# A change to a kernel

A Trainium2 kernel in raw Bass. Each change is traced through the code before it is run; then its result is given, and at the end why.

## The inputs

The reference program's inputs, by name, type and shape:

~~~text
L0_attn_Z_in: float32 [4, 256, 256]
L0_attn_A_l: float32 [32, 32]
L0_attn_r_l: float32 [1]
L0_attn_B_l: float32 [32, 32]
L0_attn_C_l: float32 [32, 32]
L0_ffn_rn_pre1: float32 [256]
L0_ffn_rn_pre2: float32 [256]
L0_ffn_rn_post1: float32 [256]
L0_ffn_rn_post2: float32 [256]
L0_ffn_rn_post: float32 [256]
L0_ffn_w_gate: float32 [256, 1024]
L0_ffn_w_up: float32 [256, 1024]
L0_ffn_w_down: float32 [1024, 256]
L0_ffn_router_w: float32 [256, 8]
L0_ffn_router_scale: float32 [256]
L0_ffn_per_expert_scale: float32 [8]
L0_ffn_we_gate: float32 [8, 256, 128]
L0_ffn_we_up: float32 [8, 256, 128]
L0_ffn_we_down: float32 [8, 128, 256]
L1_attn_w_dkv: float32 [128, 256]
L1_attn_w_q: float32 [256, 256]
L1_attn_w_uk: float32 [256, 128]
L1_attn_w_uv: float32 [256, 128]
L1_attn_w_o: float32 [256, 256]
L1_ffn_wg: float32 [256, 8]
L1_ffn_w1: float32 [8, 128, 256]
L1_ffn_w2: float32 [8, 256, 128]
~~~

## The kernel

This version passes the check below. Parts that the changes do not touch are left out, as marked.

~~~python
from collections import namedtuple
from contextlib import ExitStack
import concourse.bass as bass
from concourse import mybir
F32 = mybir.dt.float32
F32R = mybir.dt.float32r
U32 = mybir.dt.uint32
ALU = mybir.AluOpType
ACT = mybir.ActivationFunctionType
AX = mybir.AxisListType
P = 128
D = 256
TOKENS = 1024
TILES = TOKENS // P
BT = 4
BLK = BT * P
KC = D // P
E = 8
J0 = 8
U0 = J0 + E
U1 = E
LN_EPS = 1e-5
RMS_EPS = 1e-6
ROOT = float(D) ** -0.5
SA = 32
HEADS = 16
HD = D // HEADS
SLOT = 32
SEQ = 256
LAG = 2
STAGES = ["ffn0", "attn0", "ffn0", "ffn1", "attn1", "ffn1"]
NORMS = [(0, 0), (0, 1), (1, 0), (2, 0), (1, 1), (2, 1), (3, 0), (3, 1), (4, 0), (4, 1), (5, 0), (5, 1)]
HOSTED = (1, 2)
BY_ACT = 7
WA = 2 * D + 2 * P + D + D + 2 * D
W_Q, W_C, W_K, W_V, W_O = 0, 2 * D, 3 * D, 4 * D, 5 * D
PAIRS = HEADS // 2
PAIR = 2 * HD
K_ROWS = 3 * PAIR
ONE_COL = K_ROWS + 4
GROUP = 4
TURN = 6
SUM = 12
OUT_STEPS = (27, 29, 32, 34, 36, 38)
V_STEPS = (27, 44)
LN_STEPS = (57, 61)
Z_STEP = 66
HALF = PAIRS // 2
SLOTS = 8
AHEAD = 6
STACKED = 16 * 9
Stage = namedtuple("Stage", "s kind p gap k before after d0 d1")
FAR = 3.0e38
NA = 3
N_SETUP = 6
def program(nc, x_in, w0, w1, wr, pre, posts, att0, r0, ident_in, cap_in, iota_in, wa, rows_in, zeros_in, bias_in, split_out, out,
            stages=STAGES):
    with ExitStack() as ctx:
        def sb(name, shape, dt=F32):
            return ctx.enter_context(nc.sbuf_tensor(name, shape, dt))
        def sem(name):
            return ctx.enter_context(nc.semaphore(name))
        ps = ctx.enter_context(nc.psum_tensor("ps", [P, 8, 512], F32))
        x = sb("x", [P, TILES, D])
        z2 = sb("z", [P, 2, BT, D])
        zh = sb("zh", [P, KC, BLK], F32R)
        zl = sb("zl", [P, KC, BLK], F32R)
        w1_h = sb("w1_h", [P, E, 2 * D], F32R)
        w1_l = sb("w1_l", [P, E, 2 * D], F32R)
        NST = 2
# ... lines 71 to 121 left out
        with ExitStack() as first:
            def sb0(name, shape, dt=F32R):
                return first.enter_context(nc.sbuf_tensor(name, shape, dt))
# ... lines 125 to 130 left out
        bias = sb("bias", [P, 3 * P])
# ... lines 132 to 136 left out
        qs = sb("qs", [P, SLOTS, SEQ], F32R)
        ks = sb("ks", [P, SLOTS, 2, SEQ], F32R)
# ... lines 139 to 150 left out
        nmin = sb("nmin", [P, 2, 4, 2])
# ... lines 152 to 215 left out
        sel_in_s = sem("attn1_consts_loaded")
# ... lines 217 to 219 left out
        pair_s = sem("k_pair_ready")
        q_pair_s = sem("q_pair_ready")
# ... lines 222 to 234 left out
        kh_s = sem("k_hi")
        kl_s = sem("k_lo")
        v_ps = sem("v_in_psum")
        v_s = sem("v_ready")
        s_ps = sem("scores_in_psum")
        sm_s = sem("scores_biased")
# ... lines 241 to 257 left out
        yt_s = sem("attn1_tile_added")
# ... lines 259 to 273 left out
        def zt_count(p):
            return sum(1 for st in plan for b in range(2) if norm(st, b) <= p)
        def norm(st, b):
            return st.p + b * st.gap
        def last_norm(p):
            return max(i for i in range(p) if NORMS[i][1] == NORMS[p][1])
        def hosted(fb):
            return fb - 1 if fb in HOSTED else None
        def units(st, b, kind):
            return {"ffn0": U0, "ffn1": U1}[kind] * ({"ffn0": st.d0, "ffn1": st.d1}[kind] + b * (st.kind == kind))
        def before(st, b):
            return st.kind if b else st.before
        attn1_p = [st.p for st in plan if st.kind == "attn1"][0]
        blocks_before_attn1 = [st.d1 for st in plan if st.kind == "attn1"][0] if "attn1" in stages else 0
        def prepare_at(st, b):
            return 5 if b == 0 else 4
        last_ffn0 = max(st.s for st in plan if st.kind == "ffn0")
        WL = 4
        TK = 11
        PV_BANK = 5
        MISC_BANK, OUT_BANK = 6, 7
        def q_bank(b, m):
            return (3, 7 if b else 0)[m]
        def c_bank(b):
            return 2
        def k_bank(b, m):
            return ((1, MISC_BANK), (MISC_BANK, 4))[b][m]
        def v_bank(n):
            return MISC_BANK if n >= 2 else 2 + n
        def head(hd):
            return hd // 2 % SLOTS, hd % 2
        def score_bank(hd):
            return hd % 2
        def turned_bank(hd):
            return 3 + hd % 2
        def out_bank(n, t):
            return PV_BANK if t and n == 3 else OUT_BANK
        @block.sync
        def _(sp):
            def load_x(b):
                sp.dma_start(x[:, BT * b:BT * (b + 1), :],
                             x_in[BLK * b:BLK * (b + 1), :].rearrange("(t p) d -> p t d", p=P)).then_inc(x_in_s[b], 16)
            def store(lo, hi):
                sp.dma_start(out[P * lo:P * hi, :].rearrange("(t p) d -> p t d", p=P), x[:, lo:hi, :]).then_inc(out_s, 16)
            def write(b, m, kind):
                hi, lo, hi_s, lo_s = ((qh, ql, qh_s, ql_s), (kh, kl, kh_s, kl_s))[kind]
                sp.wait_ge(hi_s, 2 * b + m + 1)
                sp.wait_ge(lo_s, 2 * b + m + 1)
                for i, src in enumerate((hi, lo)):
                    sp.dma_start(split_out[kind, i, b, P * m:P * (m + 1), :], src[:, m, :].bitcast(F32))\
                      .then_inc(written_s[kind][m], 16)
            def read(h):
                n, m, i = h // 2, h % 2, h % 2
                b, cols, rows = n // 2, slice(n % 2 * SEQ, (n % 2 + 1) * SEQ), slice(P * m, P * (m + 1))
                if h >= 2:
                    sp.wait_ge(pair_s, HALF * (h - 1))
                    sp.wait_ge(q_pair_s, HALF * (h - 1))
                sp.wait_ge(written_s[0][m], 32 * (b + 1))
                for part, hl in enumerate((0, 1, 0)):
                    sp.dma_start(q_raw[PAIR * part:PAIR * (part + 1), i, :, :],
                                 split_out[0, hl, b, rows, cols].rearrange("(a r) q -> r a q", r=PAIR))\
                      .then_inc(stack_s[i], 16)
                sp.wait_ge(written_s[1][m], 32 * (b + 1))
                for part, hl in enumerate((0, 0, 1)):
                    src = split_out[1, hl, b, rows, cols].rearrange("(a e r) q -> e r a q", e=2, r=HD)
                    for e in range(2):
                        r = PAIR * part + HD * e
# ... lines 341 to 349 left out
            if "attn1" in stages:
                for b in range(2):
                    sp.wait_ge(x_s[b], last_ffn0 + 1)
                sp.dma_start(wa_raw, wa).then_inc(wa_s, 16)
                sp.dma_start(bias[:, :], bias_in).then_inc(sel_in_s, 16)
                sp.dma_start(rows_raw, rows_in).then_inc(sel_in_s, 16)
                sp.dma_start(k_raw[0:K_ROWS, :, :, :, :].rearrange("p i a e q -> p (i a e q)"),
                             zeros_in.partition_broadcast(K_ROWS)).then_inc(zero_s, 16)
                sp.wait_ge(zero_s, 16)
                for m, kind in ((0, 0), (0, 1), (1, 1), (1, 0)):
# ... lines 360 to 374 left out
        def _(pool):
# ... lines 376 to 380 left out
            def ln_scale(p):
# ... lines 382 to 389 left out
                if p:
                    pool.wait_ge(zs_s, p)
                nc.gpsimd.tensor_scalar(zs_e[:, :], mv[:, :, 1], mul, add, ALU.mult, ALU.add).then_inc(zse_s, 1)
                pool.wait_ge(zse_s, p + 1)
                if p:
# ... lines 395 to 398 left out
                if p >= BY_ACT:
                    pool.wait_ge(mean_n_s, p - BY_ACT + 1)
                    pool.wait_ge(zs_s, p + 1)
                    nc.gpsimd.tensor_tensor(shift_z[:, :], mean_n[:, :], zs[:, :], ALU.mult).then_inc(shift_z_s, 1)
            def rms(i, squares, ready, fb, mul, add):
                pool.wait_ge(squares, fb + 1)
                nc.gpsimd.tensor_scalar(ssq_e[:, i, :], ssq[:, i, :], mul, add, ALU.mult, ALU.add).then_inc(rms_e_s, 1)
                state["rms"] += 1
                pool.wait_ge(rms_e_s, state["rms"])
                nc.gpsimd.tensor_tensor(rinv[:, i, :], ssq_e[:, i, :], half[:, :], ALU.pow).then_inc(ready, 1)
            def moe_rms(fb):
                rms(1, msq_s, rm_s, fb, 1.0 / D, RMS_EPS)
            def sum_rms(fb):
                rms(2, csq_s, rc_s, fb, 4.0 / D, 4.0 * RMS_EPS)
# ... lines 413 to 434 left out
            def mask(hd):
                pool.wait_ge(exp_s, hd + 1)
                both = pbt[:, hd // 4 % 2, hd % 4, 0:2 * P].rearrange("p (c q) -> p c q", c=2)
                nc.gpsimd.affine_select(both, both, pattern=[[0, 2], [1, P]], compare_op=ALU.is_ge, fill=0.0, base=0,
                                        channel_multiplier=-1).then_inc(cap_s, 1)
            def round_pair(gp):
                h, slot = gp // HALF, gp % SLOTS
                if gp % HALF == 0:
                    pool.wait_ge(stack_s[h % 2], STACKED * (h // 2 + 1))
                if gp >= SLOTS:
                    pool.wait_ge(t_ps, 2 * (gp - SLOTS) + 2)
                nc.gpsimd.tensor_copy(ks[0:K_ROWS, slot, :, :], k_raw[0:K_ROWS, h % 2, gp % HALF, :, :]).then_inc(pair_s, 1)
            ln_scale(0)
            for st in plan:
# ... lines 449 to 479 left out
        def _(pe):
            def split3(o, lh, ll, rh, rl, start, stop, **kw):
                pe.matmul(o, lh, rh, start=start, stop=False, **kw)
                pe.matmul(o, ll, rh, start=False, stop=False, **kw)
                return pe.matmul(o, lh, rl, start=False, stop=stop, **kw)
            def transposes(p):
                pe.wait_ge(z_s, p + 1)
                if p == attn1_p + 1:
                    for done in (qh_s, ql_s):
                        pe.wait_ge(done, 2)
                    for done in (kh_s, kl_s):
                        pe.wait_ge(done, 1)
                if p == 0:
                    pe.wait_ge(ident_s, 16)
# ... lines 494 to 497 left out
                mm.then_inc(zt_s, 1)
            def logits_t(which, bank, first):
                if first:
                    pe.wait_ge(wr_split, 1)
                for kc in range(KC):
                    mm = split3(ps[:, bank, :], wr_h[:, which, kc, :], wr_l[:, which, kc, :],
                                zh[:, kc, :], zl[:, kc, :], kc == 0, kc == KC - 1)
                mm.then_inc(lgt_ps_s, 1)
            def logits(bank, n):
                pe.wait_ge(lgt_s, n + 1)
                for t in range(BT):
                    mm = pe.transpose(ps[:, bank, t * E:(t + 1) * E], lgt[:, t * P:(t + 1) * P], ident[0:E, 0:E])
                mm.then_inc(lg_ps_s, 1)
            def left_downs(st, b):
                if before(st, b) == "ffn0":
                    for i in (LAG, 1):
                        down0(units(st, b, "ffn0") - i)
                if before(st, b) == "ffn1":
                    for i in (LAG, 1):
                        down1(units(st, b, "ffn1") - i)
            def block_start(st, b):
                if before(st, b) == "ffn0":
                    pe.wait_ge(prod_s, units(st, b, "ffn0") - 1)
                if before(st, b) == "ffn1":
                    pe.wait_ge(ah1_s, units(st, b, "ffn1"))
                if before(st, b) != "attn1":
                    transposes(norm(st, b))
                left_downs(st, b)
            def split_ready(p):
                pe.wait_ge(zh_s, zt_count(p))
                pe.wait_ge(zl_s, zt_count(p))
# ... lines 529 to 625 left out
            def down1(n):
                c, slot = n % U1, (U0 * f0 + n) % NA
                pe.wait_ge(al1_s, n + 1)
                if f0 or n >= 2:
                    pe.wait_ge(acc_s, E * f0 + n - 1)
                if "attn1" in stages and n == U1 * 2:
                    pe.wait_ge(yt_s, 8)
                for t in range(BT):
                    mm = split3(ps[:, 6 - 2 * (n % 2) + t // 2, (t % 2) * D:(t % 2 + 1) * D],
                                ah[:, slot, t * P:(t + 1) * P], al[:, slot, t * P:(t + 1) * P],
                                w1_h[:, c, D:], w1_l[:, c, D:], True, True)
                mm.then_inc(down1_s, 1)
            def attn1(st):
                p = st.p
                block_start(st, 0)
                pe.wait_ge(wal_s, WL)
                split_ready(p)
                project_c(0)
                project_q(0, 0)
                project_k(0, 0)
                pe.wait_ge(acc_s, E * f0 + U1 * st.d1 - 1)
                project_k(0, 1)
                project_q(0, 1)
                project_v(0)
                project_v(1)
                transposes(p + 1)
                split_ready(p + 1)
                project_c(1)
                project_q(1, 0)
                project_k(1, 0)
                project_q(1, 1)
                project_k(1, 1)
                for s in range(4 * HEADS + SUM):
                    if s < 4 * HEADS:
                        scores(s)
                    if s % GROUP == 1 and GROUP < s < 4 * HEADS + GROUP:
                        shift_turn(s // GROUP - 1)
                    if TURN <= s < 4 * HEADS + TURN:
                        scores_t(s - TURN)
                    if s % GROUP == 0 and s >= SUM:
                        for c in range(2):
                            pv((s - SUM) // GROUP, c)
                    for n in range(3):
                        if s - HEADS * n in OUT_STEPS:
                            i = OUT_STEPS.index(s - HEADS * n)
                            (out_back, out_turn, out_project)[i % 3](n, i // 3)
                    if s in V_STEPS:
                        project_v(2 + V_STEPS.index(s))
                    if s == Z_STEP and st.after:
                        pe.wait_ge(sm_s, 4 * HEADS)
                        transposes(p + 2)
                if st.after != "ffn1":
                    for step in (out_back, out_turn, out_project):
                        step(3, 0)
                        step(3, 1)
            def project_q(b, m):
                if b and m == 0:
                    pe.wait_ge(v_s, 2)
                for kc in range(KC):
                    w = W_Q + kc * D + m * P
                    mm = split3(ps[:, q_bank(b, m), :], wa_h[:, w:w + P], wa_l[:, w:w + P], zh[:, kc, :], zl[:, kc, :],
                                kc == 0, kc == KC - 1)
                mm.then_inc(q_ps, 1)
            def project_c(b):
                if b:
                    pe.wait_ge(v_s, 1)
                for kc in range(KC):
                    w = W_C + kc * P
                    mm = split3(ps[:, c_bank(b), :], wa_h[:, w:w + P], wa_l[:, w:w + P], zh[:, kc, :], zl[:, kc, :],
                                kc == 0, kc == KC - 1)
                mm.then_inc(c_ps, 1)
            def project_k(b, m):
                pe.wait_ge(ch_s, b + 1)
                pe.wait_ge(cl_s, b + 1)
                if b and m == 0:
                    pe.wait_ge(kh_s, 2)
                    pe.wait_ge(kl_s, 2)
                w = W_K + m * P
                split3(ps[:, k_bank(b, m), :], wa_h[:, w:w + P], wa_l[:, w:w + P], ch[:, :], cl[:, :], True, True)\
                    .then_inc(k_ps, 1)
            def project_v(n):
                if n == 1:
                    pe.wait_ge(qh_s, 1)
                    pe.wait_ge(ql_s, 1)
                elif n == 2:
                    pe.wait_ge(qh_s, 4)
                    pe.wait_ge(ql_s, 4)
                    pe.wait_ge(kh_s, 4)
                    pe.wait_ge(kl_s, 4)
                elif n == 3:
                    pe.wait_ge(v_s, 3)
                for i in range(2):
                    t = 2 * (n % 2) + i
                    mm = split3(ps[:, v_bank(n), i * D:(i + 1) * D], ch[:, t * P:(t + 1) * P],
                                cl[:, t * P:(t + 1) * P], wa_h[:, W_V:W_V + D], wa_l[:, W_V:W_V + D], True, True)
                mm.then_inc(v_ps, 1)
            def scores(hd):
                slot, e = head(hd)
                if e == 0:
                    pe.wait_ge(pair_s, hd // 2 + 1)
                    pe.wait_ge(q_pair_s, hd // 2 + 1)
                if hd >= 2:
                    pe.wait_ge(sm_s, hd - 1)
                pe.matmul(ps[:, score_bank(hd), 0:P], qs[0:K_ROWS, slot, 0:P], ks[0:K_ROWS, slot, e, 0:P],
                          start=True, stop=True)
                pe.matmul(ps[:, score_bank(hd), P:3 * P], qs[0:K_ROWS, slot, P:SEQ],
                          ks[0:K_ROWS, slot, e, :], start=True, stop=True).then_inc(s_ps, 1)
            def shift_turn(g):
                if g == 0:
                    pe.wait_ge(shz_s, 2)
                    pe.wait_ge(ch_s, 2)
                    pe.wait_ge(cl_s, 2)
                    pe.wait_ge(acc_s, E * f0 + U1 * blocks_before_attn1)
                pe.wait_ge(shl_s, g + 1)
                if g:
                    pe.wait_ge(sht_s, g)
                for i in range(4):
                    mm = pe.transpose(ps[:, 2, i * P:(i + 1) * P], shift[:, g % 2, i, :], ident[:, :])
                mm.then_inc(sht_ps, 1)
            def scores_t(hd):
                slot, e = head(hd)
                bank = turned_bank(hd)
                if hd == 0:
                    pe.wait_ge(rows_s, 2)
                    pe.wait_ge(qh_s, 3)
                    pe.wait_ge(ql_s, 3)
                if hd == 1:
                    pe.wait_ge(kh_s, 4)
                    pe.wait_ge(kl_s, 4)
                pe.wait_ge(sht_s, hd // GROUP + 1)
                if hd >= 2:
                    pe.wait_ge(exp_s, hd - 1)
                pe.matmul(ps[:, bank, 0:P], ks[:, slot, e, P:SEQ], qs[:, slot, P:SEQ],
                          start=True, stop=True)
                pe.matmul(ps[:, bank, P:3 * P], ks[:, slot, e, 0:P], qs[:, slot, :],
                          start=True, stop=True).then_inc(t_ps, 1)
            def pv(g, c):
                n, gi = divmod(g, 4)
                if c == 0:
                    pe.wait_ge(cap_s, GROUP * (g + 1))
                    if gi == 0:
                        pe.wait_ge(v_s, n + 1)
                    if g:
                        pe.wait_ge(ot_s, g)
                for j in range(4):
                    o = ps[SLOT * j:SLOT * (j + 1), PV_BANK, g % 2 * SEQ + c * P:(g % 2 + 1) * SEQ]
                    mm = pe.matmul(o, va[:, 2 * (n % 2) + c, 4 * gi + j, :],
                                   pbt[:, g % 2, j, P * (1 - c):P * (3 - 2 * c)], start=c == 0, stop=c == 1,
                                   skip_group_check=True, tile_position=(0, SLOT * j))
                if c == 1:
                    mm.then_inc(pv_ps, 1)
            def out_back(n, t):
                pe.wait_ge(ot_s, 4 * (n + 1))
                if n == 3:
                    pe.wait_ge(yt_s, 2 * n)
                elif 2 * n + t:
                    pe.wait_ge(yt_s, 2 * n + t)
                for g in range(4):
                    mm = pe.transpose(ps[:, out_bank(n, t), g * P:(g + 1) * P], ot[n % 2][:, g, t * P:(t + 1) * P],
                                      ident[:, :])
                mm.then_inc(ob_ps, 1)
            def out_turn(n, t):
                pe.wait_ge(on_s, 2 * n + t + 1)
                for kc in range(KC):
                    mm = pe.transpose(ps[:, out_bank(n, t), kc * P:(kc + 1) * P], on[:, t, kc * P:(kc + 1) * P],
                                      ident[:, :])
                mm.then_inc(o2_ps, 1)
            def out_project(n, t):
                pe.wait_ge(oth_s, 2 * n + t + 1)
                pe.wait_ge(otl_s, 2 * n + t + 1)
                for kc in range(KC):
                    w = W_O + kc * D
                    mm = split3(ps[:, out_bank(n, t), 0:D], oth[n][:, t, kc, :], otl[n][:, t, kc, :],
                                wa_h[:, w:w + D], wa_l[:, w:w + D], kc == 0, kc == KC - 1)
                mm.then_inc(y_ps, 1)
            def attn0_mt(a, i):
                z = z2[:, a, :, :]
                if i == 0:
                    pe.wait_ge(z_s, NORMS.index((1, a)) + 1)
                    pe.wait_ge(a0_set, 3)
                else:
                    pe.wait_ge(mt_s, 2 * a + 1)
                for c in range(2):
                    for t in range(2):
                        mm = pe.matmul(ps[:, 7, c * D + t * P:c * D + (t + 1) * P],
                                       z[:, 2 * i + t, c * P:(c + 1) * P], m0[:, t, :], start=True, stop=True)
                mm.then_inc(mt_ps_s, 1)
            def attn0_px(a):
                pe.wait_ge(tk, TK * routed["ffn0", HOSTED[a]] + 1)
                for i in range(2):
                    mm = pe.matmul(ps[0:SA, 6, i * D:(i + 1) * D], pt[:, :], z2[0:SA, a, 2 * i, :], start=True, stop=True)
                mm.then_inc(px_ps_s, 1)
            def attn0_scores(a, i):
                pe.wait_ge(px_s, a + 1)
                if i:
                    pe.wait_ge(mt_s, 2 * a + 2)
                for c in range(2):
                    mm = pe.matmul(ps[:, 6 + i, c * D:(c + 1) * D], z2[0:SA, a, 2 * i, c * P:(c + 1) * P],
                                   pxs[:, i, :], start=True, stop=True)
                mm.then_inc(sc_ps_s, 1)
            def attn0_out(a, i):
                pe.wait_ge(mt_s, 2 * a + i + 1)
                pe.wait_ge(att_s, 2 * a + i + 1)
                pe.wait_ge(attz_s, 2 * a + i + 1)
                for dt in range(2):
                    for c in range(2):
                        mm = pe.matmul(ps[:, 6 + i, dt * D:(dt + 1) * D], mt[:, i, c, dt * P:(dt + 1) * P],
                                       att[:, i, c, :], start=c == 0, stop=c == 1)
                mm.then_inc(o0_s, 1)
# ... lines 835 to 843 left out
        def _(act):
            def weights_hi(u):
                act.wait_ge(stage_s[u % NST], 16 * (u // NST + 1))
                raw = stage[:, u % NST, :]
                if u < U0:
                    if u == 0:
                        act.wait_ge(pre_s, 16)
                    for kc in range(KC):
                        nc.scalar.activation(w0u_h[:, u, kc, :, :], raw[:, kc * D:(kc + 1) * D], ACT.Copy,
                                             scale=pre_c[:, int(u >= J0), kc:kc + 1])
                    nc.scalar.activation(w0d_h[:, u, :], raw[:, 2 * D:3 * D], ACT.Copy).then_inc(w_hi, 1)
                else:
                    nc.scalar.activation(w1_h[:, u - U0, :], raw[:, 0:2 * D], ACT.Copy).then_inc(w_hi, 1)
            def normalise(p):
                b = NORMS[p][1]
                act.wait_ge(shift_z_s, p - BY_ACT + 1)
                act.wait_ge(zt_s, zt_count(last_norm(p)))
                for t in range(BT):
                    a = nc.scalar.activation(z2[:, b, t, :], x[:, BT * b + t, :], ACT.Identity, bias=shift_z[:, t:t + 1],
                                             scale=zs[:, t:t + 1])
                a.then_inc(z_s, 1)
            def z_hi(p):
                act.wait_ge(zt_s, zt_count(p))
                for kc in range(KC):
                    a = nc.scalar.activation(zh[:, kc, :], ps[:, kc, :], ACT.Copy)
                a.then_inc(zh_s, 1)
            def squares(i, src, wait, before, done):
                act.wait_ge(*wait)
                if before[1]:
                    act.wait_ge(*before)
                for t in range(BT):
                    a = nc.scalar.activation(sq[:, t, :], src(t), ACT.Square, accum_out=ssq[:, i, t:t + 1])
                a.then_inc(done, 1)
            def logits_t_out(n, bank):
                act.wait_ge(lgt_ps_s, n + 1)
                nc.scalar.activation(lgt, ps[0:E, bank, :], ACT.Copy).then_inc(lgt_s, 1)
            def exps(n):
                act.wait_ge(lsh_s, n + 1)
                nc.scalar.activation(lex[:, :, :], lsh[:, :, :], ACT.Exp).then_inc(lex_s, 1)
            def gelu(n):
                act.wait_ge(gu_s, n + 1)
                if n >= 2:
                    act.wait_ge(prod_s, n - 1)
                nc.scalar.activation(gel[:, n % 2, :], ps[:, 2 * (n % 2), :], ACT.Gelu_apprx_tanh).then_inc(gelu_s, 1)
            def act_hi(n):
                act.wait_ge(prod_s, n + 1)
                if n >= NA:
                    act.wait_ge(down_s, n - NA + 1)
                nc.scalar.activation(ah[:, n % NA, :], act32[:, n % 2, :], ACT.Copy).then_inc(ah_s, 1)
            def moe_squares(fb):
                squares(1, lambda t: macc[:, t, :], (acc_s, E * (fb + 1)), (dsq_s, fb + 1), msq_s)
            def sum_squares(fb):
                squares(2, lambda t: comb[:, t, :], (comb_s, fb + 1), (msq_s, fb + 1), csq_s)
            def left_hi(st, b):
                if before(st, b) == "ffn0":
                    act_hi(units(st, b, "ffn0") - 1)
# ... lines 900 to 935 left out
            def ffn1(st):
                p, k = st.p, st.k
                for b in range(2):
                    for c in range(U1):
# ... lines 940 to 970 left out
                        if fb == 1 and c in (4, 5) and "attn1" in stages:
                            act.wait_ge(sel_in_s, 32)
                            slots = slice((c - 4) * SLOTS // 2, (c - 3) * SLOTS // 2)
                            nc.scalar.activation(ks[K_ROWS:P, slots, :, :].rearrange("p s e q -> p s (e q)"),
                                                 rows_raw.rearrange("p (o q) -> p o q", o=1)
                                                 .broadcast_to([P - K_ROWS, SLOTS // 2, 2 * SEQ]), ACT.Copy).then_inc(rows_s, 1)
            def q_hi(b, m):
                act.wait_ge(q_ps, 2 * b + m + 1)
                if b:
                    act.wait_ge(written_s[0][m], 32)
                nc.scalar.activation(qh[:, m, :], ps[:, q_bank(b, m), :], ACT.Copy, scale=-(HD ** -0.5)).then_inc(qh_s, 1)
            def c_hi(b):
                act.wait_ge(c_ps, b + 1)
                nc.scalar.activation(ch[:, :], ps[:, c_bank(b), :], ACT.Copy).then_inc(ch_s, 1)
            def k_hi(b, m):
                act.wait_ge(k_ps, 2 * b + m + 1)
                if b:
                    act.wait_ge(written_s[1][m], 32)
                nc.scalar.activation(kh[:, m, :], ps[:, k_bank(b, m), :], ACT.Copy).then_inc(kh_s, 1)
            def v_out(n):
                act.wait_ge(v_ps, n + 1)
                act.wait_ge(wal_s, WL + 2)
                if n >= 2:
                    act.wait_ge(pv_ps, 4 * (n - 1))
                t = 2 * (n % 2)
                nc.scalar.activation(va[:, t:t + 2, :, 0:HD], ps[:, v_bank(n), :].rearrange("p (t h d) -> p t h d", t=2, d=HD),
                                     ACT.Copy).then_inc(v_s, 1)
            def attn1(st):
                p = st.p
# ... lines 1000 to 1037 left out
                if st.after != "ffn1":
                    out_hi(3, 0)
                    out_hi(3, 1)
            def round_q(gp):
                h, slot = gp // HALF, gp % SLOTS
                if gp % HALF == 0:
                    act.wait_ge(stack_s[h % 2], STACKED * (h // 2 + 1))
                if gp >= SLOTS:
                    act.wait_ge(t_ps, 2 * (gp - SLOTS) + 2)
                nc.scalar.activation(qs[0:K_ROWS, slot, :], q_raw[0:K_ROWS, h % 2, gp % HALF, :], ACT.Copy)\
                  .then_inc(q_pair_s, 1)
            def shift_out(g):
                slot, _ = head(GROUP * g)
                act.wait_ge(sht_ps, g + 1)
                if g >= SLOTS // 2:
                    act.wait_ge(t_ps, GROUP * (g - SLOTS // 2 + 1))
                nc.scalar.activation(qs[K_ROWS:P, slot:slot + 2, :],
                                     ps[K_ROWS:P, 2, :].rearrange("p (a q) -> p a q", a=2), ACT.Copy).then_inc(sht_s, 1)
            def probs(hd):
                act.wait_ge(t_ps, hd + 1)
                if hd >= 8:
                    act.wait_ge(pv_ps, hd // GROUP - 1)
                nc.scalar.activation(pbt[:, hd // GROUP % 2, hd % GROUP, :], ps[:, turned_bank(hd), 0:3 * P], ACT.Exp,
                                     scale=-1.0).then_inc(exp_s, 1)
            def out_t(g):
                act.wait_ge(pv_ps, g + 1)
                if g >= 8:
                    act.wait_ge(ob_ps, 2 * (g // 4 - 1))
                nc.scalar.activation(ot[g // 4 % 2][:, g % 4, :], ps[:, PV_BANK, g % 2 * SEQ:(g % 2 + 1) * SEQ], ACT.Copy).then_inc(ot_s, 1)
            def out_hi(n, t):
                act.wait_ge(o2_ps, 2 * n + t + 1)
                nc.scalar.activation(oth[n][:, t, :, :].rearrange("p c q -> p (c q)"), ps[:, out_bank(n, t), 0:D], ACT.Copy)\
                  .then_inc(oth_s, 1)
            def attn0_mt(a, i):
                act.wait_ge(mt_ps_s, 2 * a + i + 1)
                nc.scalar.activation(mt[:, i, :, :], ps[:, 7, :], ACT.Copy).then_inc(mt_s, 1)
            def attn0_relu(a, i):
                act.wait_ge(sc_ps_s, 2 * a + i + 1)
                nc.scalar.activation(att[:, i, :, :], ps[:, 6 + i, :], ACT.Relu).then_inc(att_s, 1)
# ... lines 1077 to 1089 left out
        def _(dve):
            steps = {"tk": 0}
            step = sem("setup_dve")
            V = nc.vector
# ... lines 1094 to 1107 left out
            def router_weights():
                dve.wait_ge(const_s, 16 * N_SETUP)
                dve.wait_ge(pre_s, 16)
                dve.wait_ge(setup_pool, 3)
                for kc in range(KC):
                    V.tensor_scalar(wr_raw[:, 0, kc, :], wr_raw[:, 0, kc, :], pre_c[:, 2, kc:kc + 1], ROOT,
                                    ALU.mult, ALU.mult).then_inc(step, 1)
                dve.wait_ge(step, KC)
                V.tensor_copy(wr_h[:, :, :, 0:E], wr_raw[:, :, :, :]).then_inc(step, 1)
                dve.wait_ge(step, 1 + KC)
                V.tensor_tensor(wr_l[:, :, :, 0:E], wr_raw[:, :, :, :], wr_h[:, :, :, 0:E].bitcast(F32),
                                ALU.subtract).then_inc(wr_split, 1)
# ... lines 1120 to 1148 left out
            def z_lo(p):
                dve.wait_ge(zh_s, zt_count(p))
                for kc in range(KC):
                    i = V.tensor_tensor(zl[:, kc, :], ps[:, kc, :], zh[:, kc, :].bitcast(F32), ALU.subtract)
                i.then_inc(zl_s, 1)
            def tstep(i):
                i.then_inc(tk, 1)
                steps["tk"] += 1
            def tdone():
                dve.wait_ge(tk, steps["tk"])
            def take_logits(n, bank):
                dve.wait_ge(lg_ps_s, n + 1)
                tstep(V.tensor_copy(lg[:, :, :].rearrange("p t e -> p (t e)"), ps[:, bank, 0:BT * E]))
            def shift_logits(n, top):
# ... lines 1163 to 1180 left out
                tstep(V.tensor_reduce(selm[:, :, :], eq[:, :, :, 0:top], AX.X, ALU.add))
            def expert_weights(n, kind, slot):
                dve.wait_ge(lex_s, n + 1)
                tdone()
# ... lines 1185 to 1196 left out
                else:
                    V.tensor_scalar(gs1[:, :, :], gs[:, :, :], 1.0, None, ALU.add).then_inc(step, 1)
                    steps["f1"] = steps.get("f1", 0) + 1
                    dve.wait_ge(step, 1 + KC + 2 * steps["f1"] - 1)
# ... lines 1201 to 1203 left out
                assert steps["tk"] == TK * (n + 1)
            def accumulate(sums, ready, count, total, e, base, slot, n_tk):
                dve.wait_ge(ready, count)
                if e == 0:
# ... lines 1208 to 1218 left out
            def acc0(n):
                fb, c = divmod(n, U0)
                if c < J0:
                    return
                e = c - J0
                if e == 0 and fb:
                    dve.wait_ge(mn_s, fb)
                accumulate(macc, down_s, n + 1, E * fb + e, e, 6 if e % 2 == 0 else 4, fb % 2,
                           TK * (routed["ffn0", fb] + 1))
            def product(n):
                dve.wait_ge(gelu_s, n + 1)
                if n >= 2:
                    dve.wait_ge(ah_s, n - 1)
                    dve.wait_ge(al_s, n - 1)
                V.tensor_tensor(act32[:, n % 2, :], gel[:, n % 2, :], ps[:, 2 * (n % 2) + 1, :], ALU.mult)\
                 .then_inc(prod_s, 1)
            def act_lo(n):
                dve.wait_ge(ah_s, n + 1)
                if n >= NA:
                    dve.wait_ge(down_s, n - NA + 1)
                V.tensor_tensor(al[:, n % NA, :], act32[:, n % 2, :], ah[:, n % NA, :].bitcast(F32), ALU.subtract)\
                 .then_inc(al_s, 1)
            def dense_norm(fb):
                dve.wait_ge(rd_s, fb + 1)
                if fb:
                    dve.wait_ge(fin_s, fb)
                for t in range(BT):
                    i = V.scalar_tensor_tensor(comb[:, t, :], ps[:, 4 + t // 2, (t % 2) * D:(t % 2 + 1) * D],
                                               rinv[:, 0, t:t + 1], post_b[:, 0:D], ALU.mult, ALU.mult)
                i.then_inc(dn_s, 1)
            def moe_norm(fb):
                dve.wait_ge(rm_s, fb + 1)
                dve.wait_ge(dn_s, fb + 1)
                if fb:
                    dve.wait_ge(x_s[(fb - 1) % 2], x_count(fb - 1))
                for t in range(BT):
                    i = V.scalar_tensor_tensor(tmp[:, t, :], macc[:, t, :], rinv[:, 1, t:t + 1],
                                               post_b[:, D:2 * D], ALU.mult, ALU.mult)
                i.then_inc(mn_s, 1)
                dve.wait_ge(mn_s, fb + 1)
                V.tensor_tensor(comb[:, :, :], comb[:, :, :], tmp[:, :, :], ALU.add).then_inc(comb_s, 1)
            def finish0(fb, b):
                dve.wait_ge(rc_s, fb + 1)
                dve.wait_ge(comb_s, fb + 1)
                for t in range(BT):
                    i = V.scalar_tensor_tensor(tmp[:, t, :], comb[:, t, :], rinv[:, 2, t:t + 1],
                                               post_b[:, 2 * D:3 * D], ALU.mult, ALU.mult)
                i.then_inc(fin_s, 1)
                dve.wait_ge(fin_s, fb + 1)
                xb = x[:, BT * b:BT * (b + 1), :]
                V.tensor_tensor(xb, xb, tmp[:, :, :], ALU.add).then_inc(x_s[b], 1)
            def x_count(fb):
                return [st.s for st in plan if st.kind == "ffn0" and st.k == fb // 2 * 2][0] + 1
            def left_lo(st, b):
                left_acc(st, b, 3)
                if before(st, b) == "ffn0":
                    act_lo(units(st, b, "ffn0") - 1)
            def left_acc(st, b, i):
                if before(st, b) == "ffn0":
                    acc0(units(st, b, "ffn0") - i)
                if before(st, b) == "ffn1":
                    acc1(units(st, b, "ffn1") - i)
            def prepare(p, part):
                if p < norms and not (part and p >= BY_ACT):
                    (normalise if part else ln_stats)(p)
# ... lines 1284 to 1386 left out
            def stage_of(fb):
                return [st.s for st in plan if st.kind == "ffn1" and st.k == fb // 2 * 2][0]
# ... lines 1389 to 1407 left out
            def q_lo(b, m):
                dve.wait_ge(qh_s, 2 * b + m + 1)
                if b:
                    dve.wait_ge(written_s[0][m], 32)
                V.scalar_tensor_tensor(ql[:, m, :], ps[:, q_bank(b, m), :], -(HD ** -0.5), qh[:, m, :].bitcast(F32),
                                       ALU.mult, ALU.subtract).then_inc(ql_s, 1)
            def c_lo(b):
                dve.wait_ge(ch_s, b + 1)
                V.tensor_tensor(cl[:, :], ps[:, c_bank(b), :], ch[:, :].bitcast(F32), ALU.subtract).then_inc(cl_s, 1)
            def k_lo(b, m):
                dve.wait_ge(kh_s, 2 * b + m + 1)
                if b:
                    dve.wait_ge(written_s[1][m], 32)
                V.tensor_tensor(kl[:, m, :], ps[:, k_bank(b, m), :], kh[:, m, :].bitcast(F32), ALU.subtract)\
                 .then_inc(kl_s, 1)
            def attn1(st):
                p = st.p
# ... lines 1425 to 1439 left out
                k_lo(1, 1)
                for s in range(4 * HEADS + SUM):
                    if s < 4 * HEADS:
                        bias_min(s)
                    if s % GROUP == GROUP - 1 and s < 4 * HEADS:
                        shift_hi(s // GROUP)
                        shift_lo(s // GROUP)
                    for n in range(3):
                        for t in range(2):
                            if s - HEADS * n == OUT_STEPS[3 * t] + 1:
                                out_norm(n, t)
                            if s - HEADS * n == OUT_STEPS[3 * t + 1] + 2:
                                out_lo(n, t)
                            if s - HEADS * n == OUT_STEPS[3 * t + 2] + 1:
                                out_add(p, n, t)
                    if s in LN_STEPS:
                        prepare(p + 2, LN_STEPS.index(s))
                if st.after != "ffn1":
                    for t in range(2):
                        out_norm(3, t)
                    for t in range(2):
                        out_lo(3, t)
                    for t in range(2):
                        out_add(p, 3, t)
            def bias_min(hd):
                dve.wait_ge(s_ps, hd + 1)
                if hd == 0:
                    dve.wait_ge(sel_in_s, 32)
                for c, (lo, hi) in enumerate(((0, P), (P, 3 * P))):
                    s = ps[:, score_bank(hd), lo:hi]
                    i = V.tensor_tensor_reduce(s, s, bias[:, lo:hi], 1.0, FAR, ALU.add, ALU.min,
                                               nmin[:, hd // GROUP % 2, hd % GROUP // 2 * 2 + c, hd % 2:hd % 2 + 1])
                i.then_inc(sm_s, 1)
            def shifts(g):
                cols = shift[:, g % 2, :, :]
                return nmin[:, g % 2, :, :], cols[:, :, K_ROWS:K_ROWS + 2], cols[:, :, K_ROWS + 2:K_ROWS + 4]
            def shift_hi(g):
                m, hi, lo = shifts(g)
                dve.wait_ge(sm_s, GROUP * (g + 1))
                if g == 0:
                    dve.wait_ge(shz_s, 2)
                if g >= 2:
                    dve.wait_ge(sht_ps, g - 1)
                V.tensor_copy(hi.bitcast(F32R), m).then_inc(shh_s, 1)
            def shift_lo(g):
                m, hi, lo = shifts(g)
                dve.wait_ge(shh_s, g + 1)
                V.tensor_tensor(lo, m, hi, ALU.subtract).then_inc(shl_s, 1)
            def out_norm(n, t):
                c = 2 * n + t + 1
                dve.wait_ge(ob_ps, c)
                if c > 2:
                    dve.wait_ge(o2_ps, c - 2)
                o = ps[:, out_bank(n, t), :].rearrange("p (h s) -> p h s", s=SLOT)
                V.reciprocal(rec[:, t, :], o[:, :, HD]).then_inc(rec_s, 1)
                dve.wait_ge(rec_s, c)
                V.tensor_tensor(on[:, t, :].rearrange("p (h d) -> p h d", d=HD), o[:, :, 0:HD],
                                rec[:, t, :].rearrange("p (h o) -> p h o", o=1).broadcast_to([P, HEADS, HD]),
                                ALU.mult).then_inc(on_s, 1)
            def out_lo(n, t):
                dve.wait_ge(oth_s, 2 * n + t + 1)
                V.tensor_tensor(otl[n][:, t, :, :].rearrange("p c q -> p (c q)"), ps[:, out_bank(n, t), 0:D],
                                oth[n][:, t, :, :].rearrange("p c q -> p (c q)").bitcast(F32), ALU.subtract)\
                 .then_inc(otl_s, 1)
            def out_add(p, n, t):
                c = 2 * n + t + 1
                dve.wait_ge(y_ps, c)
                xt = x[:, 2 * n + t, :]
                V.tensor_tensor(xt, xt, ps[:, out_bank(n, t), 0:D], ALU.add).then_inc(yt_s, 1)
                if t == 1 and n % 2:
                    dve.wait_ge(yt_s, c)
                    V.memset(mark[:, :], 0.0).then_inc(x_s[n // 2], 1)
            def attn0_setup():
                dve.wait_ge(const_s, 16 * N_SETUP)
                for t in range(2):
                    i = V.tensor_scalar(m0[:, t, :], ident[:, :], r0c[:, 0:1], None, ALU.mult)
                i.then_inc(a0_set, 1)
                dve.wait_ge(a0_set, 1)
                V.tensor_copy(m0[0:SA, 0, 0:SA], a0[:, 0:SA]).then_inc(a0_set, 1)
                dve.wait_ge(pt_ps_s, 1)
                V.tensor_copy(pt[:, :], ps[0:SA, 7, 0:SA]).then_inc(a0_set, 1)
            def attn0_xz(a):
                dve.wait_ge(z_s, NORMS.index((1, a)) + 1)
                xb = x[:, BT * a:BT * (a + 1), :]
                V.tensor_tensor(xb, xb, z2[:, a, :, :], ALU.add).then_inc(xz_s, 1)
            def attn0_px(a):
                dve.wait_ge(px_ps_s, a + 1)
                V.tensor_copy(pxs[:, :, :].rearrange("p s d -> p (s d)"), ps[0:SA, 6, :]).then_inc(px_s, 1)
            def attn0_corner(a, i):
                dve.wait_ge(att_s, 2 * a + i + 1)
                V.tensor_tensor(att[96:P, i, 1, D - 1:D], att[96:P, i, 1, D - 1:D], cap_c[96:P, :], ALU.min)                 .then_inc(attz_s, 1)
            def attn0_add(a, i):
                dve.wait_ge(o0_s, 2 * a + i + 1)
                dve.wait_ge(xz_s, a + 1)
                xb = x[:, BT * a + 2 * i:BT * a + 2 * i + 2, :]
                V.tensor_tensor(xb, xb, ps[:, 6 + i, :].rearrange("p (t d) -> p t d", t=2), ALU.add)                 .then_inc(x_s[a] if i else upd_s, 1)
            prepare(0, 0)
            prepare(0, 1)
# ... lines 1538 to 1541 left out
def kernel(**inputs):
# ... lines 1543 to 1571 left out
    bias = np.concatenate([far[:P, :P], far[P:, :]], axis=1)
    arrays = {
        "x": a["L0_attn_Z_in"].reshape(TOKENS, D), "w0": w0, "w1": w1, "wr": wr, "pre": pre, "posts": posts,
        "att0": att0, "r0": a["L0_attn_r_l"], "ident": np.eye(P, dtype=np.float32), "cap": cap,
        "iota": np.tile(np.arange(E, dtype=np.float32), BT), "wa": wa,
# ... lines 1577 to 1580 left out
    args = [nc.dram_tensor(f"in_{k}_dram", v.shape, mybir.dt.from_np(v.dtype), kind="ExternalInput").ap()
            for k, v in arrays.items()]
    out = nc.dram_tensor("out_dram", (TOKENS, D), F32, kind="ExternalOutput").ap()
    split_out = nc.dram_tensor("split_out", (2, 2, 2, D, BLK), F32, kind="Internal").ap()
# ... lines 1585 to 1588 left out
~~~

## The check

Each version is built for the chip and then run in the instruction-level simulator with its race detector on. The run must end, and the outputs must be finite and agree with the reference within bounds. A version can fail by a data race, a semaphore race, a deadlock, NaN or inf, wrong values, a read of memory that it has not written, or a refusal by the build. The simulator fills memory that was never written with NaN and refuses most reads of bytes that still belong to an earlier tile. The race detector takes semaphore waits and drains, with what follows from them, as order. Queue order serves between TensorE's matmuls and transposes, except in the row-tile case below; on another engine it does not order a compute instruction's write after an earlier compute instruction's read, whatever the distance. It also counts as data races, when nothing orders them, two engines on one PSUM bank and 32-partition quadrant, reads included; two matmuls from different row tiles of one tiling mode into one bank and quadrant; and two Pool instructions in which different Q7 cores both read or both write the same 16 partitions, the cores being counted from each operand's start partition. A wait on an engine's compute instruction covers its earlier compute instructions. Most reads of SBUF or PSUM bytes last written under another tensor's name are refused, padding included.

## Change 1, to the kernel above

~~~diff
--- before.py
+++ after.py
@@ -42,7 +42,7 @@
 TURN = 6
 SUM = 12
 OUT_STEPS = (27, 29, 32, 34, 36, 38)
-V_STEPS = (27, 44)
+V_STEPS = (25, 41)
 LN_STEPS = (57, 61)
 Z_STEP = 66
 HALF = PAIRS // 2
@@ -299,11 +299,12 @@
         def k_bank(b, m):
             return ((1, MISC_BANK), (MISC_BANK, 4))[b][m]
         def v_bank(n):
-            return MISC_BANK if n >= 2 else 2 + n
+            return OUT_BANK if n >= 2 else 2 + n
         def head(hd):
             return hd // 2 % SLOTS, hd % 2
-        def score_bank(hd):
-            return hd % 2
+        def pair_scores(gp):
+            bank = ps[:, gp % 2, :]
+            return bank[:, 0:SEQ], bank[:, SEQ:2 * SEQ], ps[:, MISC_BANK, 0:SEQ]
         def turned_bank(hd):
             return 3 + hd % 2
         def out_bank(n, t):
@@ -710,26 +711,29 @@
                 elif n == 2:
                     pe.wait_ge(qh_s, 4)
                     pe.wait_ge(ql_s, 4)
-                    pe.wait_ge(kh_s, 4)
-                    pe.wait_ge(kl_s, 4)
                 elif n == 3:
-                    pe.wait_ge(v_s, 3)
+                    pe.wait_ge(yt_s, 2)
                 for i in range(2):
                     t = 2 * (n % 2) + i
                     mm = split3(ps[:, v_bank(n), i * D:(i + 1) * D], ch[:, t * P:(t + 1) * P],
                                 cl[:, t * P:(t + 1) * P], wa_h[:, W_V:W_V + D], wa_l[:, W_V:W_V + D], True, True)
                 mm.then_inc(v_ps, 1)
             def scores(hd):
-                slot, e = head(hd)
+                gp, e = divmod(hd, 2)
+                slot, k_both = gp % SLOTS, ks[0:K_ROWS, gp % SLOTS, :, :]
+                both, *second = pair_scores(gp)
                 if e == 0:
-                    pe.wait_ge(pair_s, hd // 2 + 1)
-                    pe.wait_ge(q_pair_s, hd // 2 + 1)
-                if hd >= 2:
-                    pe.wait_ge(sm_s, hd - 1)
-                pe.matmul(ps[:, score_bank(hd), 0:P], qs[0:K_ROWS, slot, 0:P], ks[0:K_ROWS, slot, e, 0:P],
-                          start=True, stop=True)
-                pe.matmul(ps[:, score_bank(hd), P:3 * P], qs[0:K_ROWS, slot, P:SEQ],
-                          ks[0:K_ROWS, slot, e, :], start=True, stop=True).then_inc(s_ps, 1)
+                    pe.wait_ge(pair_s, gp + 1)
+                    pe.wait_ge(q_pair_s, gp + 1)
+                    if gp == 0:
+                        for done in (kh_s, kl_s):
+                            pe.wait_ge(done, 4)
+                    if gp >= 2:
+                        pe.wait_ge(sm_s, 2 * gp - 3)
+                    pe.matmul(both, qs[0:K_ROWS, slot, 0:P], k_both[:, :, 0:P], start=True, stop=True)
+                elif gp:
+                    pe.wait_ge(sm_s, 2 * gp)
+                pe.matmul(second[e], qs[0:K_ROWS, slot, P:SEQ], k_both[:, e, :], start=True, stop=True).then_inc(s_ps, 1)
             def shift_turn(g):
                 if g == 0:
                     pe.wait_ge(shz_s, 2)
@@ -776,6 +780,8 @@
                     mm.then_inc(pv_ps, 1)
             def out_back(n, t):
                 pe.wait_ge(ot_s, 4 * (n + 1))
+                if t == 0 and n < 2:
+                    pe.wait_ge(v_s, 3 + n)
                 if n == 3:
                     pe.wait_ge(yt_s, 2 * n)
                 elif 2 * n + t:
@@ -1465,10 +1471,14 @@
                 dve.wait_ge(s_ps, hd + 1)
                 if hd == 0:
                     dve.wait_ge(sel_in_s, 32)
-                for c, (lo, hi) in enumerate(((0, P), (P, 3 * P))):
-                    s = ps[:, score_bank(hd), lo:hi]
-                    i = V.tensor_tensor_reduce(s, s, bias[:, lo:hi], 1.0, FAR, ALU.add, ALU.min,
-                                               nmin[:, hd // GROUP % 2, hd % GROUP // 2 * 2 + c, hd % 2:hd % 2 + 1])
+                both, *second = pair_scores(hd // 2)
+                e, row = hd % 2, hd % GROUP // 2 * 2
+                parts = [(second[e], slice(P, 3 * P), row + 1, e)]
+                if e == 0:
+                    parts = [(both[:, P * j:P * (j + 1)], slice(0, P), row, j) for j in range(2)] + parts
+                for s, cols, c, j in parts:
+                    i = V.tensor_tensor_reduce(s, s, bias[:, cols], 1.0, FAR, ALU.add, ALU.min,
+                                               nmin[:, hd // GROUP % 2, c, j:j + 1])
                 i.then_inc(sm_s, 1)
             def shifts(g):
                 cols = shift[:, g % 2, :, :]
~~~

### Trace

1. The hunks in order.
- `V_STEPS` goes from (27, 44) to (25, 41).
- `v_bank(n)` for n >= 2 moves from bank 6 to bank 7.
- `score_bank` gives way to `pair_scores(gp)`: bank gp%2 columns 0:256, the same bank's columns 256:512, and bank 6 columns 0:256.
- `project_v` loses `kh_s`/`kl_s` 4 at n = 2, and `v_s` 3 becomes `yt_s` 2 at n = 3.
- `scores` writes both heads' first-half scores at e = 0, then one second half per head, under new `sm_s` thresholds and a `kh_s`/`kl_s` 4 wait.
- `out_back` gains `v_s` 3+n for t = 0, n < 2.
- `bias_min` does three reductions for even heads and one for odd heads.

2. Are the new matmuls legal, with the same meaning? `both` is [128, 256] and the moving operand `k_both[:, :, 0:P]` is [96, 2, 128], so 256 columns meet 256 columns. Each head has its own `ks` plane, while the query rows `qs[0:K_ROWS, slot, 0:P]` were already shared by e = 0 and 1. Head j therefore lands in columns 128j to 128j+127. `both` plus `second[0]` is 512 fp32, exactly the 2 KiB bank that the Trainium skill's PSUM page allows. Each matmul starts and stops its own group, so a cleared written-bit loses no partial sum. The moving operand has two free dimensions against a flat output; sizes agree, and no printed line forbids it.

3. Does `bias_min` read finished, correct columns? It waits `s_ps` >= hd+1. For hd = 0 that increment sits on `second[0]`, issued after the `both` matmul; matmuls complete in program order and the wait covers the earlier one. Even heads write nmin [row, 0], [row, 1] and [row+1, 0]; odd heads write [row+1, 1]. For hd = 6 and 7, row = 2 and group slot = 1, giving [2,0], [2,1], [3,0], [3,1]. The old index was `hd % GROUP // 2 * 2 + c` with `hd % 2`, the same four cells. Bias columns 0:128 and 128:384 match as before. One PSUM and one SBUF input per VectorE instruction holds.

4. Can PE overwrite a bank still being reduced? Bank gp%2 was last used by head 2gp-4, whose reduction brings `sm_s` to 2gp-3; the line is `pe.wait_ge(sm_s, 2 * gp - 3)`. Trips:
- gp = 2 waits 1, which is head 0.
- gp = 16 waits 29, which is head 28.
- gp = 31 waits 59, which is head 58.

All three reductions of the even head precede its increment. Bank 6 was last used by head 2gp-1, whose count is 2gp; the line is `pe.wait_ge(sm_s, 2 * gp)`. Trips: gp = 1 waits 2, gp = 31 waits 62. While VectorE reads bank 6 for head 2gp-1, PE may write only bank gp%2, and head 2gp-2 sits in the other bank. No shared bank is left.

5. The thresholds loosened for even heads, so nmin reuse needs a check. Head 4g+8 rewrites nmin slot g%2, read last by `shift_lo(g)` at step 4g+3. `scores(4g+8)` waits `sm_s` >= 4g+5, set by `bias_min(4g+4)`, which VectorE issues after `shift_lo(g)`. `bias_min(4g+8)` waits on that score's `s_ps`, so the chain is: read, sm_s, score, s_ps, write. For g = 0, head 8 waits 5, set by head 4 after `shift_lo(0)`. Ordered by waits, not merely by queue.

6. Who held bank 6 before the first odd score? `project_k(0,1)` and `project_k(1,0)`, read by `k_hi` and `k_lo`. The four-count waits now stand at gp = 0, before anything enters bank 6. Earlier `down1` use is covered by `acc_s` before `project_k(0, 1)`. Could the new wait deadlock? `k_lo(1, 1)` precedes VectorE's loop and itself needs `kh_s` 4, so `bias_min(0)` already depended on it. A ScalarE instruction that needs a reduced score could not have preceded that `k_hi` either. No new cycle. Banks 0 and 1 held early projections; the first pairs wait on the DMAs of the split q and k, as before.

7. Bank 7 for V. Its previous holder is `project_q(1,1)`; n = 2 keeps `qh_s`/`ql_s` 4. Dropping the k waits there is covered by scores(0), earlier on PE. At s = 25 PE writes bank 7; `v_out(2)` needs `pv_ps` 4, met by pv(3) at s = 24. At s = 27 `out_back(0,0)` waits `v_s` 3, so ScalarE has read the bank before it is overwritten.

8. For n = 3 at s = 41, the bank's last user is the output of token tile 1: turn at 36, project at 38, `out_add` at VectorE step 39 raising `yt_s` to 2. The wait is `yt_s` 2, and step 39 needs nothing later than PE step 39 on VectorE (`shift_hi(9)` needs `sht_ps` 8, from `shift_turn(7)` at s = 33). The removed `v_s` 3 follows through `out_back(0,0)`. `v_out(3)` needs `pv_ps` 8, from pv(7) at s = 40. `out_back(1,0)` at s = 43 waits `v_s` 4 and `yt_s` 2. Tile slots in `va` hold: pv(8) at 44 wants `v_s` 3, pv(12) at 60 wants 4.

9. Could the new `v_s` waits stall against ScalarE order? ScalarE's loop, lines 1000 to 1037, is left out, so the step at which it issues `v_out` is not shown. PE can run to its step 27 or 43 without `v_out`, and every score, turn and pv of that step precedes `out_back`. A cycle would need ScalarE to want a later PE result before `v_out`; no printed line shows that.

10. After the last scores: at `Z_STEP` 66 PE waits `sm_s` 64 before `transposes(p + 2)`, so banks 0, 1 and 6 are all reduced before reuse. `down1` still waits `yt_s` 8, which covers bank 7. `ks` slots are rewritten only after `t_ps` of both heads, and those matmuls follow the scores on PE.

11. Weighing: no printed access is unordered, and the values land in the same cells. The riskiest new access is V in bank 7 between two output projections; `pe.wait_ge(v_s, 3 + n)` and `pe.wait_ge(yt_s, 2)` close it. The remaining doubt is ScalarE's unseen position of `v_out`, which would show as a hang. The forecast is a pass.

Verdict before the run: it passes the check (chance of passing: 83 in 100).

### Result

The version passed the check. It also gave the right result on a Trainium2 chip.

## Why change 1 passed

A near version failed with a data race:

~~~text
PsumBankConflict: PSUM bank conflict (core 0): DVE READ(ps) and the earlier PE WRITE(ps) both use PSUM bank 6, partitions 0-31, and nothing orders them: the earlier instruction is PE instruction #2056 and engine DVE is only synchronized with PE instructions through #2055.
Prior Instruction I-3161 :  PE Matmult wait:S[q_pair_ready]>=2 out=[dt.float32@ps_set+3328:[[4096, 128], [1, 256]]] in=[dt.float32r@ks_set+512:[[4096, 96], [256, 2], [1, 128]], dt.float32r@qs_set+256:[[2048, 96], [1, 128]]] start_tensor_calc=True stop_tensor_calc=True tile_size=(128, 128) tile_position=(0, 0) 
[cut]
~~~

From that version to this one (the hunks that bear on the fault; 2 others are left out):

~~~diff
--- before.py
+++ after.py
@@ -304,8 +304,6 @@
             return hd // 2 % SLOTS, hd % 2
         def pair_scores(gp):
-            return ps[:, MISC_BANK, gp % 2 * SEQ:(gp % 2 + 1) * SEQ], ps[:, gp % 2, :]
-        def head_scores(hd):
-            first, second = pair_scores(hd // 2)
-            return first[:, hd % 2 * P:(hd % 2 + 1) * P], second[:, hd % 2 * SEQ:(hd % 2 + 1) * SEQ]
+            bank = ps[:, gp % 2, :]
+            return bank[:, 0:SEQ], bank[:, SEQ:2 * SEQ], ps[:, MISC_BANK, 0:SEQ]
         def turned_bank(hd):
             return 3 + hd % 2
@@ -721,18 +719,20 @@
                                 cl[:, t * P:(t + 1) * P], wa_h[:, W_V:W_V + D], wa_l[:, W_V:W_V + D], True, True)
                 mm.then_inc(v_ps, 1)
-            def scores(gp):
-                slot = gp % SLOTS
-                first, second = pair_scores(gp)
-                pe.wait_ge(pair_s, gp + 1)
-                pe.wait_ge(q_pair_s, gp + 1)
-                if gp == 0:
-                    for done in (kh_s, kl_s):
-                        pe.wait_ge(done, 3)
-                if gp >= 2:
-                    pe.wait_ge(sm_s, 2 * gp - 2)
-                both = ks[0:K_ROWS, slot, :, :]
-                pe.matmul(first, qs[0:K_ROWS, slot, 0:P], both[:, :, 0:P], start=True, stop=True)
-                pe.matmul(second, qs[0:K_ROWS, slot, P:SEQ], both.rearrange("p e q -> p (e q)"),
-                          start=True, stop=True).then_inc(s_ps, 1)
+            def scores(hd):
+                gp, e = divmod(hd, 2)
+                slot, k_both = gp % SLOTS, ks[0:K_ROWS, gp % SLOTS, :, :]
+                both, *second = pair_scores(gp)
+                if e == 0:
+                    pe.wait_ge(pair_s, gp + 1)
+                    pe.wait_ge(q_pair_s, gp + 1)
+                    if gp == 0:
+                        for done in (kh_s, kl_s):
+                            pe.wait_ge(done, 4)
+                    if gp >= 2:
+                        pe.wait_ge(sm_s, 2 * gp - 3)
+                    pe.matmul(both, qs[0:K_ROWS, slot, 0:P], k_both[:, :, 0:P], start=True, stop=True)
+                elif gp:
+                    pe.wait_ge(sm_s, 2 * gp)
+                pe.matmul(second[e], qs[0:K_ROWS, slot, P:SEQ], k_both[:, e, :], start=True, stop=True).then_inc(s_ps, 1)
             def shift_turn(g):
                 if g == 0:
~~~

The riskiest place is bank 6, the only score bank not alternated between pairs: every odd head's second half lands in `ps[:, MISC_BANK, 0:SEQ]`. Before that write, `elif gp: pe.wait_ge(sm_s, 2 * gp)` makes PE wait until heads 0 to 2gp-1 are reduced, so the previous bank-6 reader, head 2gp-1, has finished. The alternating banks need less: `sm_s` 2gp-3 covers head 2gp-4, the last reader of bank gp%2.

The near version gave alternate pairs different column halves of bank 6, with `gp % 2 * SEQ`, and waited only `if gp >= 2: pe.wait_ge(sm_s, 2 * gp - 2)`. In the message, offset 3328 is 6·512 + 256, and `q_pair_ready` >= 2 marks gp = 1, which had no `sm_s` wait. The matmul went to bank 6 while VectorE was ordered only through #2055, likely pair 0's increment. The message names the reader only as DVE; likely it is `bias_min` on pair 0.

The deciding rule is the PSUM page's, and the message names a bank and partitions, not columns: two engines need order per bank and quadrant, and disjoint columns do not help. The skill page measures wrong reads and an error for such overlaps; no chip run of the near version is shown.

The trace in hindsight. The forecast was right. Step 4 decided it: thresholds 29 and 59 for gp = 16 and 31 on the alternating bank, 2 and 62 for gp = 1 and 31 on bank 6, all recounted. Step 6 is loosely supported for bank 0: it held `project_q(0, 1)`; the printed lines that close it are the `qh_s`/`ql_s` 2 waits in `transposes` and then `split_ready(p + 1)`. Step 9 rested on ScalarE's left-out loop, and step 10 on a partly left-out `transposes`. The pass settles step 9's doubt about a hang, in the simulator and in the chip run reported.

To carry over. When score tiles are repacked so that successive pairs share a PSUM bank, check the reader's count before each write to that bank as a whole, starting with the first trip that skips the wait; separate columns give no protection.
